# A change to a kernel

A Trainium2 kernel in Tile for eight cores. Each change is traced through the code before it is run; then its result is given, and at the end why.

## The inputs

From the reference program:

~~~python
kernel_name = 'mk_macaron_d1_jaxref_r8_dacf1b'
~~~

The reference program's inputs, by name, type and shape, before any split over the cores:

~~~text
L0_attn_x: bfloat16 [8, 512, 128]
L0_attn_Wq: bfloat16 [128, 128]
L0_attn_bq: bfloat16 [128]
L0_attn_Wk: bfloat16 [128, 128]
L0_attn_bk: bfloat16 [128]
L0_attn_Wv: bfloat16 [128, 128]
L0_attn_bv: bfloat16 [128]
L0_attn_Wo: bfloat16 [128, 128]
L0_attn_bo: bfloat16 [128]
L0_ffn_conv_w: bfloat16 [128, 128, 3]
L0_ffn_conv_b: bfloat16 [128]
L0_ffn_wqkv: bfloat16 [384, 128]
L0_ffn_bqkv: bfloat16 [384]
L0_ffn_wo: bfloat16 [128, 128]
L0_ffn_bo: bfloat16 [128]
L0_ffn_ln1_g: bfloat16 [128]
L0_ffn_ln1_b: bfloat16 [128]
L0_ffn_gate_w: bfloat16 [128, 8]
L0_ffn_gate_b: bfloat16 [8]
L0_ffn_w1: bfloat16 [8, 128, 512]
L0_ffn_b1: bfloat16 [8, 512]
L0_ffn_w2: bfloat16 [8, 512, 128]
L0_ffn_b2: bfloat16 [8, 128]
L0_ffn_ln2_g: bfloat16 [128]
L0_ffn_ln2_b: bfloat16 [128]
~~~

## The kernel

This version passes the check below.

~~~python
import heapq
import numpy as np
import ml_dtypes
import concourse.bass as bass
from concourse import mybir
F32 = mybir.dt.float32
BF16 = mybir.dt.bfloat16
ACT = mybir.ActivationFunctionType
OP = mybir.AluOpType
AX = mybir.AxisListType
ET = mybir.EngineType
P = 128
NT = 4
S = 512
D = 128
H = 16
HD = 8
E = 8
DFF = 512
EPS = 1e-5
SCALE = HD ** -0.5
CORES = [list(range(8))]
NBANK = 8
RES = 0
def input_shard_spec():
    return {"L0_attn_x": (("core_a", "core_b", "hbm"), None, None)}
def _consts():
    p = np.arange(P)
    ident = np.eye(P, dtype=np.float32)
    z = np.eye(P, dtype=np.float32)
    z[127, :127] = -1.0
    row0 = np.zeros((P, P), np.float32)
    row0[0:2, :] = 1.0
    onehot = np.zeros((P, E, P), np.float32)
    for e in range(E):
        onehot[e, e, 127] = 1.0
    bd = ((p[:, None] // HD) == (p[None, :] // HD)).astype(np.float32)
    rmask = (((p[:, None] // HD) % 4) == np.arange(4)[None, :]).astype(np.float32)
    mask4 = np.repeat(rmask[:, :, None], P, axis=2).reshape(P, 512)
    not127 = (p != 127).astype(np.float32)[:, None]
    is127 = (p == 127).astype(np.float32)[:, None]
    cb = np.concatenate([ident, mask4, z, row0, onehot.reshape(P, -1)], axis=1)
    cf = np.concatenate([bd, rmask, not127, is127], axis=1)
    return cb.astype(ml_dtypes.bfloat16), np.ascontiguousarray(cf)
class Val:
    def __init__(self, name, ps=False, t0=0.0):
        self.name, self.ps, self.t0 = name, ps, t0
        self.writers, self.readers = [], []
        self.bank = None
        self.rd_eng, self.rd_fin = None, 0.0
        self.left = 0
        self.ap = None
class Op:
    __slots__ = ("engs", "fn", "ins", "outs", "deps", "users", "prio", "idx", "start", "eng", "nleft", "bias", "rdy", "name")
LAT = {"PE": 260.0, "ACT": 190.0, "DVE": 135.0, "POOL": 110.0}
class Graph:
    def __init__(self):
        self.ops = []
        self.bias = 0.0
    def op(self, engs, fn, ins, outs, name=""):
        o = Op()
        o.engs, o.fn, o.ins, o.outs, o.name = engs, fn, list(ins), list(outs), name
        o.idx, o.bias, o.start = len(self.ops), self.bias, None
        o.deps, o.users = set(), []
        for v in ins:
            o.deps.update(v.writers)
            v.readers.append(o)
        o.rdy = max([v.t0 for v in ins], default=0.0)
        for v in outs:
            v.writers.append(o)
        self.ops.append(o)
        return o
    def schedule(self):
        ops = self.ops
        for o in ops:
            o.nleft = len(o.deps)
            for d in o.deps:
                d.users.append(o)
            for v in o.ins:
                if v.ps:
                    v.left += 1
        for o in reversed(ops):
            c = min(o.engs.values()) + min(LAT[e] for e in o.engs)
            o.prio = c + max([u.prio for u in o.users], default=0.0)
        for o in ops:
            o.prio += o.bias
        free = list(range(NBANK))
        engs = ["PE", "ACT", "DVE", "POOL"]
        busy = {e: 0.0 for e in engs}
        ready = {e: [] for e in engs}
        pend = []
        seq = 0
        ev = [0.0]
        def arrive(o):
            heapq.heappush(pend, (o.rdy, o.idx, o))
            heapq.heappush(ev, o.rdy)
        for o in ops:
            if o.nleft == 0:
                arrive(o)
        order = []
        release = []
        t = 0.0
        done = 0
        while done < len(ops):
            if not ev:
                raise RuntimeError("no progress: " + " ".join(o.name for e in engs for _, _, o in ready[e])[:500])
            t = heapq.heappop(ev)
            while release and release[0][0] <= t + 1e-9:
                _, b = heapq.heappop(release)
                free.append(b)
            while pend and pend[0][0] <= t + 1e-9:
                _, _, o = heapq.heappop(pend)
                for e in o.engs:
                    heapq.heappush(ready[e], (-o.prio, o.idx, o))
            for e in engs:
                if busy[e] > t + 1e-9:
                    continue
                skipped = []
                got = None
                avail = len(free)
                while ready[e]:
                    it = heapq.heappop(ready[e])
                    o = it[2]
                    if o.start is not None:
                        continue
                    hold = max([v.rd_fin for v in o.ins if v.ps and v.rd_eng not in (None, e)], default=0.0)
                    if hold > t + 1e-9:
                        heapq.heappush(ev, hold)
                        skipped.append(it)
                        continue
                    need = sum(1 for v in o.outs if v.ps and v.bank is None)
                    if need and need > avail:
                        skipped.append(it)
                        if need >= 4 and RES:
                            avail = -1
                        continue
                    got = o
                    break
                for it in skipped:
                    heapq.heappush(ready[e], it)
                if got is None:
                    continue
                o = got
                o.start, o.eng = t, e
                c = o.engs[e]
                for v in o.outs:
                    if v.ps and v.bank is None:
                        v.bank = free.pop(0)
                end = t + c
                busy[e] = end
                heapq.heappush(ev, end)
                fin = end + LAT[e]
                for v in o.ins:
                    if v.ps:
                        v.rd_eng, v.rd_fin = e, fin
                        v.left -= 1
                        if v.left == 0:
                            heapq.heappush(release, (end + 60.0, v.bank))
                            heapq.heappush(ev, end + 60.0)
                for u in o.users:
                    u.nleft -= 1
                    u.rdy = max(u.rdy, fin)
                    if u.nleft == 0:
                        arrive(u)
                order.append(o)
                done += 1
        self.makespan = max(busy.values())
        self.work = {e: sum(o.engs[o.eng] for o in ops if o.eng == e) for e in engs}
        order.sort(key=lambda o: (o.start, o.idx))
        return order
def dve(n, ptr=0, mode=1):
    return 66 + n / 0.96 / mode + 60 * ptr
def act(n, ptr=0, sb=False):
    return (93 if sb else 51) + n / 1.2 + 93 * ptr
def pool_tt(n):
    return 130 + 1.93 * n
def pool_ts(n):
    return 315 + 0.83 * n
MM = 68.0
class Builder:
    def __init__(self, tc, ins, outs):
        self.tc, self.nc, self.ins, self.outs = tc, tc.nc, ins, outs
        self.g = Graph()
        self.started = set()
    def mm(self, out, lhsT, rhs, start=True, stop=True):
        self.nc.tensor.matmul(out, lhsT, rhs, start=start, stop=stop, skip_group_check=True)
    def tr(self, out, in_):
        n = in_.shape[0]
        self.nc.tensor.transpose(out, in_, self.ident[0:n, 0:n])
    def bank(self, v, dtype=F32):
        b = self.banks[v.bank][:]
        return b.bitcast(BF16) if dtype == BF16 else b
    def first(self, v):
        if v in self.started:
            return False
        self.started.add(v)
        return True
    def ps(self, name):
        return Val(name, ps=True)
    def new(self, shape, dtype, name, bufs=4):
        return self.sp.tile(shape, dtype, name=name, tag=name, bufs=bufs)[:]
    def eng(self, o):
        return {"ACT": self.nc.scalar, "DVE": self.nc.vector, "POOL": self.nc.gpsimd}[o.eng]
    def op(self, engs, fn, ins, outs, name=""):
        return self.g.op(engs, fn, ins, outs, name)
    def evac(self, dst, dstv, src, srcv, n, bias=None, extra=(), dtype=F32, name="evac"):
        nc = self.nc
        def fn(o):
            d, s = dst(), src()
            if o.eng == "ACT":
                if bias is None:
                    nc.scalar.copy(d, s)
                else:
                    nc.scalar.activation(d, s, ACT.Identity, bias=bias())
            else:
                if bias is None:
                    nc.vector.tensor_copy(d, s)
                else:
                    nc.vector.tensor_scalar(d, s, bias(), None, OP.add)
        p = 0 if bias is None else 1
        self.op({"DVE": dve(n, p, 2 if dtype == BF16 else 1), "ACT": act(n, p)}, fn, [srcv, *extra], [dstv], name)
    def norm_stats(self, src, srcv):
        st = self.stt[self.sti % len(self.stt)]
        self.sti += 1
        box = {}
        v1, v2, v3 = Val("st"), Val("mv"), Val("rs")
        nc = self.nc
        self.op({"DVE": dve(D)}, lambda o: nc.vector.bn_stats(st[:, 0:6], src()), [srcv], [v1], "bnst")
        def aggr(o):
            box["mv"] = self.new([P, 2], F32, "mv", 8)
            nc.vector.bn_aggr(box["mv"], st[:])
        self.op({"DVE": 75}, aggr, [v1], [v2], "bnag")
        def pw(o):
            box["rs"] = self.new([P, 1], F32, "rs", 8)
            nc.gpsimd.tensor_tensor(box["rs"], box["mv"][:, 1:2], self.nhalf[:, 0:1], OP.pow)
        self.op({"POOL": 520}, pw, [v2], [v3], "pow")
        return box, v2, v3
    def ln_T(self, src, srcv, dst, dstv, sb=True):
        nc = self.nc
        box, v2, v3 = self.norm_stats(src, srcv)
        xv, tv = Val("xn"), self.ps("xnTp")
        def xn(o):
            box["xn"] = self.new([P, D], BF16, "xn")
            nc.vector.tensor_scalar(box["xn"], src(), box["mv"][:, 0:1], box["rs"], OP.subtract, OP.mult)
        self.op({"DVE": dve(D, 2, 1)}, xn, [srcv, v2, v3], [xv], "xn")
        self.op({"PE": MM}, lambda o: self.tr(self.bank(tv, BF16)[:, 0:128], box["xn"]), [xv, self.v_ident], [tv], "T")
        self.evac(dst, dstv, lambda: self.bank(tv, BF16)[:, 0:128], tv, 128, dtype=BF16)
    def load(self):
        nc, ins, w = self.nc, self.ins, self.wp
        cbn, cfn = _consts()
        cbd = nc.inline_tensor(cbn, name="constb")
        cfd = nc.inline_tensor(cfn, name="constf")
        T = lambda shape, dt, name: w.tile(shape, dt, name=name)
        self.x = T([P, NT, D], BF16, "x")
        xin = ins["L0_attn_x"].rearrange("b (t p) d -> p (b t) d", p=P)
        cb, cf = T([P, cbn.shape[1]], BF16, "cb"), T([P, cfn.shape[1]], F32, "cf")
        cw, wqkv = T([P, D, 3], BF16, "cw"), T([P, 3, D], BF16, "wqkv")
        rows, rows2, rows3 = T([4, P], BF16, "rows"), T([2, P], BF16, "rows2"), T([3, P], BF16, "rows3")
        bo2, wo = T([P, D], BF16, "bo2"), T([P, D], BF16, "wo")
        w1 = T([P, E, DFF], BF16, "w1")
        b1, gw, gb = T([P, DFF], BF16, "b1"), T([P, E], BF16, "gw"), T([P, E], BF16, "gb")
        b2, b2r, l1r = T([P, D], BF16, "b2"), T([8, D], BF16, "b2r"), T([8, D], BF16, "l1r")
        self.w2, aw = T([P, E, 4, D], BF16, "w2"), T([P, 4, D], BF16, "aw")
        nc.gpsimd.memset(b1[:], 0.0)
        nc.vector.memset(bo2[:], 0.0)
        nc.vector.memset(gb[:], 0.0)
        nc.vector.memset(b2[:], 0.0)
        def brow(name, key):
            t = T([P, D], BF16, name)
            nc.sync.dma_start(out=t[:], in_=ins[key][:].partition_broadcast(P))
            return t
        nc.sync.dma_start(out=self.x[:], in_=xin)
        nc.scalar.dma_start(out=wqkv[:], in_=ins["L0_ffn_wqkv"].rearrange("(a p) i -> p a i", p=P))
        nc.sync.dma_start(out=cb[:, 0:640], in_=cbd[:, 0:640])
        nc.scalar.dma_start(out=cw[:], in_=ins["L0_ffn_conv_w"][:, :, :])
        nc.sync.dma_start(out=rows[0:1, :], in_=ins["L0_ffn_conv_b"][:].unsqueeze(0))
        nc.sync.dma_start(out=rows[1:4, :], in_=ins["L0_ffn_bqkv"].rearrange("(a i) -> a i", a=3))
        for i, n in enumerate(["L0_ffn_ln1_g", "L0_ffn_ln1_b"]):
            nc.scalar.dma_start(out=rows2[i:i + 1, :], in_=ins[n][:].unsqueeze(0))
        nc.scalar.preload_act_table(ACT.Exp)
        nc.sync.dma_start(out=cb[:, 640:], in_=cbd[:, 640:])
        for i in range(2):
            nc.sync.dma_start(out=w1[:, 2 * i:2 * i + 2, :], in_=ins["L0_ffn_w1"][2 * i:2 * i + 2].rearrange("e d f -> d e f"))
        nc.sync.dma_start(out=b1[0:8, :], in_=ins["L0_ffn_b1"][:, :])
        for i in range(2, 4):
            nc.sync.dma_start(out=w1[:, 2 * i:2 * i + 2, :], in_=ins["L0_ffn_w1"][2 * i:2 * i + 2].rearrange("e d f -> d e f"))
        nc.sync.dma_start(out=wo[:], in_=ins["L0_ffn_wo"][:, :])
        nc.sync.dma_start(out=bo2[0:1, :], in_=ins["L0_ffn_bo"][:].unsqueeze(0))
        nc.sync.dma_start(out=bo2[1:2, :], in_=ins["L0_ffn_conv_b"][:].unsqueeze(0))
        nc.sync.dma_start(out=gw[:], in_=ins["L0_ffn_gate_w"][:, :])
        nc.sync.dma_start(out=gb[0:1, :], in_=ins["L0_ffn_gate_b"][:].unsqueeze(0))
        self.g1_b = brow("g1_b", "L0_ffn_ln1_g")
        for i in range(4):
            nc.sync.dma_start(out=self.w2[:, 2 * i:2 * i + 2], in_=ins["L0_ffn_w2"][2 * i:2 * i + 2].rearrange("e (c f) d -> f e c d", f=P))
        nc.sync.dma_start(out=b2r[:], in_=ins["L0_ffn_b2"][:, :])
        nc.sync.dma_start(out=l1r[:], in_=ins["L0_ffn_ln1_b"][:].partition_broadcast(8))
        self.g2_b = brow("g2_b", "L0_ffn_ln2_g")
        self.b2ln_b = brow("b2ln_b", "L0_ffn_ln2_b")
        nc.sync.dma_start(out=cf[:], in_=cfd[:, :])
        for i, k in enumerate(["L0_attn_Wq", "L0_attn_Wk", "L0_attn_Wv", "L0_attn_Wo"]):
            nc.sync.dma_start(out=aw[:, i, :], in_=ins[k][:, :])
        for i, n in enumerate(["L0_attn_bq", "L0_attn_bk", "L0_attn_bv"]):
            nc.sync.dma_start(out=rows3[i:i + 1, :], in_=ins[n][:].unsqueeze(0))
        self.abo_b = brow("abo_b", "L0_attn_bo")
        self.aWo = aw[:, 3, :]
        self.ident = cb[:, 0:128]
        self.mask4 = cb[:, 128:640].rearrange("p (j t) -> p j t", j=4)
        self.zmat = cb[:, 640:768]
        self.row0 = cb[:, 768:896]
        self.onehot = cb[:, 896:896 + E * P].rearrange("p (e m) -> p e m", e=E)
        self.bd, self.rmask = cf[:, 0:128], cf[:, 128:132]
        self.not127, self.is127 = cf[:, 132:133], cf[:, 133:134]
        V = lambda n, t: Val(n, t0=t)
        self.v_ident, self.v_cf, self.v_cb2 = V("ident", 3600), V("cf", 20000), V("cb2", 6000)
        self.v_x = V("x", 2700)
        self.nhalf = T([P, 4], F32, "nhalf")
        nc.gpsimd.memset(self.nhalf[:], -0.5)
        self.stt = [T([P, 9], F32, f"stt{i}") for i in range(8)]
        self.sti = 0
        for t in self.stt:
            nc.gpsimd.memset(t[:, 6:8], 0.0)
            nc.gpsimd.memset(t[:, 8:9], EPS * D)
        self.xnT = [T([P, S + 2], BF16, f"xnT{i}") for i in range(2)]
        for t in self.xnT:
            nc.vector.memset(t[:, 0:1], 0.0)
            nc.vector.memset(t[:, S + 1:S + 2], 0.0)
        self.vaug = [T([P, NT, H, HD + 1], BF16, f"vaug{i}") for i in range(2)]
        for t in self.vaug:
            nc.vector.memset(t[:, :, :, HD:HD + 1], 1.0)
        self.ppad = [T([P, P], BF16, f"ppad{i}") for i in range(4)]
        for t in self.ppad:
            nc.vector.memset(t[:], 0.0)
        self.awm = T([P, 3, 4, D], BF16, "awm")
        nc.gpsimd.memset(self.awm[:], 0.0)
        self.v_p = [Val(f"ppad{i}") for i in range(4)]
        g = self.g
        g.bias = 40000.0
        self.cwT, self.wqkvT = T([P, 3, D], BF16, "cwT"), T([P, 3, D], BF16, "wqkvT")
        self.v_cwT, self.v_wqkvT, self.v_cols, self.v_cols2, self.v_cols3 = Val("cwT"), Val("wqkvT"), Val("cols"), Val("cols2"), Val("cols3")
        vcw, vqkv, vrows, vrows2, vrows3 = V("cw", 3600), V("wqkv", 3300), V("rows", 5000), V("rows2", 4500), V("rows3", 22000)
        def tgroup(srcs, srcv, dst, dstv, n, name):
            pv = self.ps(name)
            def fn(o):
                for k, s in enumerate(srcs):
                    self.tr(self.bank(pv, BF16)[:, 128 * k:128 * k + s.shape[0]], s)
            self.op({"PE": MM * len(srcs)}, fn, [srcv, self.v_ident], [pv], name)
            self.evac(lambda: dst, dstv, lambda: self.bank(pv, BF16)[:, 0:n], pv, n, dtype=BF16)
        tgroup([wqkv[:, k, :] for k in range(3)], vqkv, self.wqkvT[:].rearrange("p a b -> p (a b)"), self.v_wqkvT, 384, "wqkvTp")
        self.gT, self.v_gT = T([P, 3, 3 * D], BF16, "gT"), [Val(f"gT{k}") for k in range(3)]
        for k in range(3):
            pg = self.ps("gTp")
            self.op({"PE": 390}, lambda o, k=k, pg=pg: self.mm(self.bank(pg)[:, 0:384], cw[:, :, k], self.wqkvT[:].rearrange("p a b -> p (a b)")),
                    [vcw, self.v_wqkvT], [pg], "gTp")
            self.evac(lambda k=k: self.gT[:, k, :], self.v_gT[k], lambda pg=pg: self.bank(pg)[:, 0:384], pg, 384)
        self.cols, self.cols2, self.cols3 = T([P, 4], F32, "cols"), T([P, 2], F32, "cols2"), T([P, 3], F32, "cols3")
        tgroup([rows[:, :]], vrows, self.cols[:], self.v_cols, 4, "colsp")
        cbc, v_cbc, pbb = T([P, 1], BF16, "cbc"), Val("cbc"), self.ps("bbp")
        self.op({"DVE": 80}, lambda o: nc.vector.tensor_copy(cbc[:], self.cols[:, 0:1]), [self.v_cols], [v_cbc], "cbc")
        def bbfn(o):
            for a in range(3):
                self.mm(self.bank(pbb)[:, a:a + 1], self.wqkvT[:, a, :], cbc[:])
        self.op({"PE": 120}, bbfn, [v_cbc, self.v_wqkvT], [pbb], "bbp")
        self.bqkv, self.v_bqkv = T([P, 3], F32, "bqkv"), Val("bqkv")
        self.op({"DVE": 80}, lambda o: nc.vector.tensor_tensor(self.bqkv[:], self.bank(pbb)[:, 0:3], self.cols[:, 1:4], OP.add),
                [pbb, self.v_cols], [self.v_bqkv], "bqkv")
        g.bias = 10000.0
        tgroup([cw[:, :, k] for k in range(3)], vcw, self.cwT[:].rearrange("p a b -> p (a b)"), self.v_cwT, 384, "cwTp")
        tgroup([rows2[:, :]], vrows2, self.cols2[:], self.v_cols2, 2, "cols2p")
        g.bias = 0.0
        tgroup([rows3[:, :]], vrows3, self.cols3[:], self.v_cols3, 3, "cols3p")
        self.c = {n: self.cols2[:, i:i + 1] for i, n in enumerate(["g1", "b1"])}
        self.c.update({n: self.cols3[:, i:i + 1] for i, n in enumerate(["aq", "ak", "av"])})
        self.woT = T([P, D], BF16, "woT")
        self.v_woT = Val("woT")
        tgroup([wo[:, :]], V("wo", 10000), self.woT[:], self.v_woT, 128, "woTp")
        bvc = T([P, 1], BF16, "bvc")
        vbvc, pv = Val("bvc"), self.ps("bop")
        self.op({"DVE": 80}, lambda o: nc.vector.tensor_copy(bvc[:], self.bqkv[:, 2:3]), [self.v_bqkv], [vbvc], "bvc")
        def bofn(o):
            self.mm(self.bank(pv)[:, 0:128], bvc[:].broadcast_to([P, P]), self.woT[:], True, False)
            self.mm(self.bank(pv)[:, 0:128], self.row0, bo2[:], False, True)
        self.op({"PE": 150}, bofn, [vbvc, self.v_woT, self.v_cb2, V("bo2", 11000)], [pv], "bop")
        self.bo, self.v_bo = T([P, D], BF16, "bo"), Val("bo")
        self.evac(lambda: self.bo[:], self.v_bo, lambda: self.bank(pv)[:, 0:128], pv, 128)
        self.mT, v_mT = T([P, P], BF16, "mT"), Val("mT")
        self.op({"DVE": 200}, lambda o: nc.vector.tensor_scalar(self.mT[:], self.zmat, self.c["g1"], None, OP.mult), [self.v_cb2, self.v_cols2], [v_mT])
        v_mT2 = Val("mT2")
        self.op({"DVE": 80}, lambda o: nc.vector.tensor_copy(self.mT[:, 127:128], self.c["b1"]), [v_mT, self.v_cols2], [v_mT2])
        self.gp, self.v_gp = T([P, E], BF16, "gp"), Val("gp")
        pgp = self.ps("gpp")
        def gfn(o):
            b = self.bank(pgp)[:, 0:E]
            self.mm(b, self.mT[:], gw[:, :], True, False)
            self.mm(b, self.onehot[:, 0, :], gb[:, :], False, True)
        self.op({"PE": 80}, gfn, [v_mT2, V("gw", 11500)], [pgp])
        self.evac(lambda: self.gp[:], self.v_gp, lambda: self.bank(pgp)[:, 0:E], pgp, E)
        self.w1p, self.v_w1p = T([P, E, DFF], BF16, "w1p"), [Val(f"w1p{e}") for e in range(E)]
        for e in range(E):
            pw1 = self.ps("w1pp")
            vw1 = V(f"w1{e}", 7500 + 450 * e)
            def wfn(o, e=e, pw1=pw1):
                self.mm(self.bank(pw1), self.mT[:], w1[:, e, :], True, False)
                self.mm(self.bank(pw1), self.onehot[:, e, :], b1[:, :], False, True)
            self.op({"PE": 500}, wfn, [v_mT2, vw1], [pw1], "w1p")
            self.evac(lambda e=e: self.w1p[:, e, :], self.v_w1p[e], lambda pw1=pw1: self.bank(pw1), pw1, 512)
        self.b2, self.v_b2 = b2, Val("b2")
        self.op({"POOL": 400}, lambda o: nc.gpsimd.tensor_tensor(b2[0:8, :], b2r[:], l1r[:], OP.add), [V("b2r", 19000)], [self.v_b2])
        self.v_w2 = [V(f"w2{e}", 14000 + 750 * e) for e in range(E)]
        self.v_g1 = V("g1b", 12500)
        self.g2h, self.b2h, self.v_g2h, self.v_b2h = T([P, D], F32, "g2h"), T([P, D], F32, "b2h"), Val("g2h"), Val("b2h")
        vg2 = V("g2", 20000)
        self.op({"POOL": pool_ts(128)}, lambda o: nc.gpsimd.tensor_scalar(self.g2h[:], self.g2_b[:], 0.5, 0.0, OP.mult, OP.add), [vg2], [self.v_g2h])
        self.op({"POOL": pool_ts(128)}, lambda o: nc.gpsimd.tensor_scalar(self.b2h[:], self.b2ln_b[:], 0.5, 0.0, OP.mult, OP.add), [vg2], [self.v_b2h])
        self.v_awm = Val("awm")
        vaw = V("aw", 21000)
        for i in range(3):
            for r in range(4):
                def afn(o, i=i, r=r):
                    nc.gpsimd.tensor_copy(self.awm[:, i, r, :].rearrange("p (q r d) -> p q r d", q=4, r=4)[:, :, r, :],
                                          aw[:, i, :].rearrange("p (q r d) -> p q r d", q=4, r=4)[:, :, r, :])
                self.op({"POOL": 340}, afn, [vaw], [self.v_awm])
        self.v_abo = V("abo", 22500)
    def qkv(self, i, t):
        nc = self.nc
        a, b = 128 * t, 128 * t + 128
        near = [self.v_xnT[i][u] for u in (t - 1, t, t + 1) if 0 <= u < NT]
        pq, pkv = self.ps("q"), self.ps("kv")
        def qfn(o):
            for k in range(3):
                self.mm(self.bank(pq)[:, 0:128], self.gT[:, k, 0:128], self.xnT[i][:, a + k:b + k], k == 0, k == 2)
        def kvfn(o):
            bk = self.bank(pkv)
            for k in range(3):
                self.mm(bk[:, 0:128], self.gT[:, k, 128:256], self.xnT[i][:, a + k:b + k], k == 0, k == 2)
            for k in range(3):
                self.mm(bk[:, 128:256], self.xnT[i][:, a + k:b + k], self.gT[:, k, 256:384], k == 0, k == 2)
        self.op({"PE": 3 * MM}, qfn, near + self.v_gT, [pq], "q")
        self.op({"PE": 6 * MM}, kvfn, near + self.v_gT, [pkv], "kv")
        def mfn(o):
            nc.vector.scalar_tensor_tensor(self.qm[i][:, :, a:b], self.bank(pq)[:, 0:128].unsqueeze(1).broadcast_to([P, 4, P]), self.bqkv[:, 0:1],
                                           self.mask4, OP.add, OP.mult)
        self.op({"DVE": dve(512, 1)}, mfn, [pq, self.v_ident, self.v_bqkv], [self.v_q[i][t]], "qmask")
        self.evac(lambda: self.kT[i][:, a:b], self.v_k[i][t], lambda: self.bank(pkv)[:, 0:128], pkv, 128, bias=lambda: self.bqkv[:, 1:2], extra=[self.v_bqkv])
        self.evac(lambda: self.vaug[i][:, t, :, 0:HD], self.v_v[i][t], lambda: self.bank(pkv)[:, 128:256].rearrange("p (h d) -> p h d", h=H), pkv, 128)
    def pair(self, i, cv, q, kt):
        nc = self.nc
        sv = [self.ps("s") for _ in range(4)]
        def sfn(o):
            for j in range(4):
                for g in range(4):
                    self.mm(self.bank(sv[g])[:, 128 * j:128 * j + 128], self.kT[i][32 * g:32 * g + 32, 128 * kt:128 * kt + 128],
                            self.qm[i][32 * g:32 * g + 32, j, 128 * q:128 * q + 128])
        self.op({"PE": 490}, sfn, [self.v_q[i][q], self.v_k[i][kt]], sv, "S")
        for g in range(4):
            box = {}
            pv = Val("pr")
            def efn(o, g=g, box=box):
                box["p"] = self.new([P, 4, P], BF16, "pr", 12)
                nc.scalar.activation(box["p"].rearrange("p b c -> p (b c)"), self.bank(sv[g]), ACT.Exp, scale=SCALE)
            self.op({"ACT": act(512)}, efn, [sv[g]], [pv], "exp")
            def avfn(o, g=g, box=box):
                c = self.bank(cv)[:, 0:H * (HD + 1)].rearrange("p (h d) -> p h d", h=H)
                for j in range(4):
                    h = 4 * g + j
                    self.mm(c[:, h, :], box["p"][:, j, :], self.vaug[i][:, kt, h, :], self.first(cv), False)
            self.op({"PE": 104}, avfn, [pv, self.v_v[i][kt]], [cv], "AV")
    def normalize(self, cv):
        nc = self.nc
        box = {}
        rv, nv, tv, ov = Val("rc"), Val("cn"), self.ps("cxTp"), Val("cxT")
        box["cnv"] = nv
        c = lambda: self.bank(cv)[:, 0:H * (HD + 1)].rearrange("p (h d) -> p h d", h=H)
        def rfn(o):
            box["rc"] = self.new([P, H], F32, "rc")
            nc.vector.reciprocal(box["rc"], c()[:, :, HD])
        self.op({"DVE": 200}, rfn, [cv], [rv], "recip")
        def nfn(o):
            box["cn"] = self.new([P, H, HD], BF16, "cn")
            nc.vector.tensor_tensor(box["cn"], c()[:, :, 0:HD], box["rc"].unsqueeze(2).broadcast_to([P, H, HD]), OP.mult)
        self.op({"DVE": dve(128)}, nfn, [cv, rv], [nv], "cn")
        self.op({"PE": MM}, lambda o: self.tr(self.bank(tv, BF16)[:, 0:128], box["cn"].rearrange("p h d -> p (h d)")), [nv], [tv], "T")
        def dst():
            box["cxT"] = self.new([P, P], BF16, "cxT")
            return box["cxT"]
        self.evac(dst, ov, lambda: self.bank(tv, BF16)[:, 0:128], tv, 128, dtype=BF16)
        return box, ov
    def post(self, i, t, cbox, cxv, xres, xresv, out, outv):
        nc = self.nc
        box = {}
        rv = self.ps("r")
        def pre(o):
            r = self.bank(rv)[:, 0:128]
            self.mm(r, self.ident, self.bo[:], True, False)
            for k in range(3):
                self.mm(r, self.xnT[i][:, 128 * t + k:128 * t + 128 + k], self.cwT[:, k, :], False, False)
        self.op({"PE": 4 * MM}, pre, [cbox["cnv"], self.v_cwT, self.v_bo], [rv], "res")
        self.op({"PE": MM}, lambda o: self.mm(self.bank(rv)[:, 0:128], cbox["cxT"], self.woT[:], False, True), [cxv, self.v_woT], [rv], "out")
        r = lambda: self.bank(rv)[:, 0:128]
        sbx, v2, v3 = self.norm_stats(r, rv)
        xhv, tv, xtv = Val("xh"), self.ps("xhTp"), Val("xhT")
        def xh(o):
            box["xh"] = self.new([P, D], BF16, "xh")
            nc.vector.tensor_scalar(box["xh"], r(), sbx["mv"][:, 0:1], sbx["rs"], OP.subtract, OP.mult)
        self.op({"DVE": dve(D, 2)}, xh, [rv, v2, v3], [xhv], "xh")
        self.op({"PE": MM}, lambda o: self.tr(self.bank(tv, BF16)[:, 0:128], box["xh"]), [xhv], [tv], "T")
        def xt(o):
            box["xhT"] = self.new([P, P], BF16, "xhT")
            nc.vector.tensor_scalar(box["xhT"], self.bank(tv, BF16)[:, 0:128], self.not127, self.is127, OP.mult, OP.add)
        self.op({"DVE": dve(D, 2, 2)}, xt, [tv, self.v_cf], [xtv], "xhT")
        xgv = Val("xg")
        def xg(o):
            box["xg"] = self.new([P, D], BF16, "xg")
            self.eng(o).tensor_tensor(box["xg"], box["xh"], self.g1_b[:], OP.mult)
        self.op({"POOL": pool_tt(128)}, xg, [xhv, self.v_g1], [xgv], "xg")
        lv, mxv, exv, rsv, ppv = self.ps("lg"), Val("mx"), Val("ex"), Val("rsm"), Val("pp")
        lg = lambda: self.bank(lv)[:, 0:E]
        self.op({"PE": 30}, lambda o: self.mm(lg(), box["xhT"], self.gp[:]), [xtv, self.v_gp], [lv], "gate")
        def mx(o):
            box["mx"] = self.new([P, 1], F32, "mx")
            nc.vector.tensor_reduce(out=box["mx"], in_=lg(), op=OP.max, axis=AX.X, negate=True)
        self.op({"DVE": 75}, mx, [lv], [mxv], "gmax")
        def ex(o):
            box["ex"] = self.new([P, E], F32, "ex")
            box["sm"] = self.new([P, 1], F32, "sm")
            nc.scalar.activation(box["ex"], lg(), ACT.Exp, bias=box["mx"], accum_out=box["sm"])
        self.op({"ACT": 245}, ex, [lv, mxv], [exv], "gexp")
        def rs(o):
            box["rsm"] = self.new([P, 1], F32, "rsm")
            nc.vector.reciprocal(box["rsm"], box["sm"])
        self.op({"DVE": 75}, rs, [exv], [rsv], "grec")
        pp = self.ppad[t]
        self.op({"DVE": 133}, lambda o: nc.vector.tensor_scalar(pp[:, 0:E], box["ex"], box["rsm"], None, OP.mult), [exv, rsv], [ppv], "pp")
        xev = [Val("xe0"), Val("xe1")]
        for hh in range(2):
            bv = self.ps("pb")
            def bfn(o, hh=hh, bv=bv):
                for e in range(4):
                    self.mm(self.bank(bv)[:, 128 * e:128 * e + 128], pp[:, 4 * hh + e:4 * hh + e + 1].broadcast_to([P, P]), self.ident)
            self.op({"PE": 4 * MM}, bfn, [ppv, self.v_ident], [bv], "pb")
            def xe(o, hh=hh, bv=bv):
                box[f"xe{hh}"] = self.new([P, 4, P], BF16, f"xe{hh}")
                nc.vector.tensor_tensor(box[f"xe{hh}"], self.bank(bv).rearrange("p (e t) -> p e t", e=4),
                                        box["xhT"].unsqueeze(1).broadcast_to([P, 4, P]), OP.mult)
            self.op({"DVE": dve(512)}, xe, [bv, xtv], [xev[hh]], "xe")
        pTp, pTv, yv = self.ps("pTp"), Val("pT"), self.ps("y")
        self.op({"PE": MM}, lambda o: self.tr(self.bank(pTp, BF16)[:, 0:128], pp[:]), [ppv], [pTp], "T")
        def pdst():
            box["pT"] = self.new([P, P], BF16, "pT")
            return box["pT"]
        self.evac(pdst, pTv, lambda: self.bank(pTp, BF16)[:, 0:128], pTp, 128, dtype=BF16)
        y = lambda: self.bank(yv)[:, 0:128]
        hvs = []
        for e in range(E):
            zv, hv = self.ps("z"), Val("h")
            def zfn(o, e=e, zv=zv):
                for c in range(4):
                    self.mm(self.bank(zv)[:, 128 * c:128 * c + 128], self.w1p[:, e, 128 * c:128 * c + 128], box[f"xe{e // 4}"][:, e % 4, :])
            self.op({"PE": 4 * MM}, zfn, [xev[e // 4], self.v_w1p[e]], [zv], "z")
            def hfn(o, e=e, zv=zv):
                box[f"h{e}"] = self.new([P, 4, P], BF16, "h", 10)
                hf = box[f"h{e}"].rearrange("p c t -> p (c t)")
                if o.eng == "ACT":
                    nc.scalar.activation(hf, self.bank(zv), ACT.Relu)
                else:
                    nc.vector.tensor_scalar(hf, self.bank(zv), 0.0, None, OP.max)
            self.op({"DVE": dve(512), "ACT": act(512)}, hfn, [zv], [hv], "relu")
            def yfn(o, e=e):
                for c in range(4):
                    self.mm(y(), box[f"h{e}"][:, c, :], self.w2[:, e, c, :], self.first(yv), False)
            self.op({"PE": 4 * MM}, yfn, [hv, self.v_w2[e]], [yv], "y")
        def yres(o):
            self.mm(y(), self.ident, box["xg"], self.first(yv), False)
            self.mm(y(), box["pT"], self.b2[:], False, False)
        self.op({"PE": 2 * MM}, yres, [xgv, pTv, self.v_b2], [yv], "yres")
        sb2, w2v, w3v = self.norm_stats(y, yv)
        t1v, xbv = Val("t1"), Val("xb")
        def xb(o):
            box["xb"] = self.new([P, D], F32, "xb")
            nc.gpsimd.tensor_tensor(box["xb"], xres(), self.b2h[:], OP.add)
        self.op({"POOL": pool_tt(128)}, xb, [xresv, self.v_b2h], [xbv], "xb")
        def t1(o):
            box["t1"] = self.new([P, D], F32, "t1")
            nc.vector.scalar_tensor_tensor(box["t1"], y(), sb2["mv"][:, 0:1], self.g2h[:], OP.subtract, OP.mult)
        self.op({"DVE": dve(128, 1)}, t1, [yv, w2v, self.v_g2h], [t1v], "t1")
        self.op({"DVE": dve(128, 1)}, lambda o: nc.vector.scalar_tensor_tensor(out(), box["t1"], sb2["rs"], box["xb"], OP.mult, OP.add),
                [t1v, w3v, xbv], [outv], "x2")
    def dilated(self, t, x2, x2v, x3, x3v):
        nc = self.nc
        box = {}
        xbv, xTv = Val("xb3"), Val("xT")
        def xb(o):
            box["xb"] = self.new([P, D], F32, "xb3")
            nc.gpsimd.tensor_tensor(box["xb"], x2(), self.abo_b[:], OP.add)
        self.op({"POOL": pool_tt(128)}, xb, [x2v, self.v_abo], [xbv], "xb3")
        def xTd():
            box["xT"] = self.new([P, 32, 4], BF16, "xT")
            return box["xT"].rearrange("p s r -> p (s r)")
        self.ln_T(x2, x2v, xTd, xTv)
        pv = self.ps("dqkv")
        def qfn(o):
            for a in range(3):
                for r in range(4):
                    self.mm(self.bank(pv)[:, 32 * a:32 * a + 32], self.awm[:, a, r, :], box["xT"][:, :, r], r == 0, r == 3)
        self.op({"PE": 12 * 26}, qfn, [xTv, self.v_awm], [pv], "dqkv")
        qv, vv, prv, sv = Val("dq"), Val("dv"), Val("dpr"), self.ps("dsc")
        def qd():
            box["q"] = self.new([P, 32], F32, "dq")
            return box["q"]
        def vd():
            box["v"] = self.new([P, 32], F32, "dv")
            return box["v"]
        self.evac(qd, qv, lambda: self.bank(pv)[:, 0:32], pv, 32, bias=lambda: self.c["aq"], extra=[self.v_cols3])
        self.evac(vd, vv, lambda: self.bank(pv)[:, 64:96], pv, 32, bias=lambda: self.c["av"], extra=[self.v_cols3])
        def pr(o):
            box["pr"] = self.new([P, 32], F32, "dpr")
            nc.vector.scalar_tensor_tensor(box["pr"], self.bank(pv)[:, 32:64], self.c["ak"], box["q"], OP.add, OP.mult)
        self.op({"DVE": dve(32, 1)}, pr, [pv, qv], [prv], "dpr")
        self.op({"PE": 120}, lambda o: self.mm(self.bank(sv)[:, 0:32], self.bd, box["pr"]), [prv, self.v_cf], [sv], "dS")
        sc = lambda: self.bank(sv)[:, 0:32].rearrange("p (n s) -> p n s", n=2)
        mv, dv, ev, smv, rcv, rmv, atv, aTv = (Val(n) for n in ["dmx", "ddf", "dex", "dsm", "drc", "drm", "dat", "daT"])
        def mx(o):
            box["mx"] = self.new([P, 2], F32, "dmx")
            nc.vector.tensor_reduce(out=box["mx"], in_=sc(), op=OP.max, axis=AX.X)
        self.op({"DVE": 100}, mx, [sv], [mv], "dmx")
        def df(o):
            box["df"] = self.new([P, 2, 16], F32, "ddf")
            nc.vector.tensor_tensor(box["df"], sc(), box["mx"].unsqueeze(2).broadcast_to([P, 2, 16]), OP.subtract)
        self.op({"DVE": 100}, df, [sv, mv], [dv], "ddf")
        def ex(o):
            box["ex"] = self.new([P, 2, 16], F32, "dex")
            nc.scalar.activation(box["ex"].rearrange("p n s -> p (n s)"), box["df"].rearrange("p n s -> p (n s)"), ACT.Exp, scale=SCALE)
        self.op({"ACT": act(32, 0, True)}, ex, [dv], [ev], "dex")
        def sm(o):
            box["sm"] = self.new([P, 2], F32, "dsm")
            nc.vector.tensor_reduce(out=box["sm"], in_=box["ex"], op=OP.add, axis=AX.X)
        self.op({"DVE": 100}, sm, [ev], [smv], "dsm")
        def rc(o):
            box["rc"] = self.new([P, 2], F32, "drc")
            nc.vector.reciprocal(box["rc"], box["sm"])
        self.op({"DVE": 81}, rc, [smv], [rcv], "drc")
        def rm(o):
            box["rm"] = self.new([P, 2, 4], F32, "drm")
            nc.vector.tensor_tensor(box["rm"], box["rc"].unsqueeze(2).broadcast_to([P, 2, 4]), self.rmask.unsqueeze(1).broadcast_to([P, 2, 4]), OP.mult)
        self.op({"DVE": 78}, rm, [rcv, self.v_cf], [rmv], "drm")
        def at(o):
            box["at"] = self.new([P, 2, 16], F32, "dat")
            self.eng(o).tensor_tensor(box["at"], box["v"].rearrange("p (n s) -> p n s", n=2), box["ex"], OP.mult)
        self.op({"POOL": pool_tt(32)}, at, [vv, ev], [atv], "dat")
        def aT(o):
            box["aT"] = self.new([P, 2, 16, 4], BF16, "daT")
            nc.vector.tensor_tensor(box["aT"], box["at"].unsqueeze(3).broadcast_to([P, 2, 16, 4]),
                                    box["rm"].unsqueeze(2).broadcast_to([P, 2, 16, 4]), OP.mult)
        self.op({"DVE": dve(128)}, aT, [atv, rmv], [aTv], "daT")
        ov = self.ps("dout")
        self.op({"PE": MM}, lambda o: self.mm(self.bank(ov)[:, 0:128], box["aT"].rearrange("p n s r -> p (n s r)"), self.aWo), [aTv], [ov], "dout")
        self.op({"DVE": dve(128)}, lambda o: nc.vector.tensor_tensor(x3, self.bank(ov)[:, 0:128], box["xb"], OP.add), [ov, xbv], [x3v], "x3")
    def send(self, t):
        nc = self.nc
        inc = self.cc.remote_dma_broadcast_einops(self.every[t][:], self.mine[t][:], remote_sem=self.cc.sems[t], repeat="R p f -> S p R f")
        self.cc.wait_inc(self.cc.sems[t], inc, acquire=[self.every[t][:]])
        nc.sync.dma_start(out=self.outs[0][:, 128 * t:128 * t + 128, :].rearrange("r p d -> p r d"), in_=self.every[t][:])
    def build(self):
        tc, nc = self.tc, self.nc
        with tc.sbuf_pool(name="w", bufs=1) as self.wp, tc.sbuf_pool(name="sp", bufs=4) as self.sp, \
                tc.psum_pool(name="pb", bufs=1) as pb:
            w = self.wp
            self.banks = [pb.tile([P, 512], F32, name=f"bank{i}") for i in range(NBANK)]
            warm = w.tile([P, 512], BF16, name="warm")
            nc.vector.memset(warm[:], 0.0)
            self.load()
            for i in range(8):
                self.mm(self.banks[7][:], warm[:, 0:128], warm[:])
            T = lambda n, shape, dt: [w.tile(shape, dt, name=f"{n}{i}") for i in range(2)]
            self.kT = T("kT", [P, S], BF16)
            self.qm = T("qm", [P, 4, S], BF16)
            VV = lambda n: [[Val(f"{n}{i}{t}") for t in range(NT)] for i in range(2)]
            self.v_xnT, self.v_k, self.v_q, self.v_v = VV("xnT"), VV("k"), VV("q"), VV("v")
            x2 = [w.tile([P, D], F32, name=f"x2_{t}") for t in range(NT)]
            x3 = [w.tile([P, D], F32, name=f"x3_{t}") for t in range(NT)]
            v2, v3, vo = ([Val(f"{n}{t}") for t in range(NT)] for n in ("x2", "x3", "out"))
            g = self.g
            BB = 1500.0
            xt = lambda i, t: self.xnT[i][:, 1 + 128 * t:129 + 128 * t]
            g.bias = 30000.0
            for t in range(NT):
                self.ln_T(lambda t=t: self.x[:, t, :], self.v_x, lambda t=t: xt(0, t), self.v_xnT[0][t])
            for t in range(NT):
                self.qkv(0, t)
            for t in range(NT):
                g.bias = -BB * t
                cv = self.ps("ctx")
                for kt in range(NT):
                    self.pair(0, cv, t, kt)
                cbox, cxv = self.normalize(cv)
                self.post(0, t, cbox, cxv, lambda t=t: self.x[:, t, :], self.v_x, lambda t=t: x2[t][:], v2[t])
                self.dilated(t, lambda t=t: x2[t][:], v2[t], x3[t][:], v3[t])
                self.ln_T(lambda t=t: x3[t][:], v3[t], lambda t=t: xt(1, t), self.v_xnT[1][t])
            for t in range(NT):
                g.bias = 0.0
                self.qkv(1, t)
            for t in range(NT):
                g.bias = -BB * t
                cv = self.ps("ctx")
                for kt in range(NT):
                    self.pair(1, cv, t, kt)
                cbox, cxv = self.normalize(cv)
                self.post(1, t, cbox, cxv, lambda t=t: x3[t][:], v3[t], lambda t=t: self.mine[t][:], vo[t])
                g.op({"POOL": 80}, lambda o, t=t: self.send(t), [vo[t]], [], "send")
            mine = [w.tile([P, D], BF16, name=f"mine{t}") for t in range(NT)]
            every = [w.tile([P, 8, D], BF16, name=f"every{t}") for t in range(NT)]
            order = g.schedule()
            print("estimate", g.makespan, {k: int(v) for k, v in g.work.items()}, len(order))
            with tc.collective(replica_groups=CORES, shared_outs=[t[:] for t in every], sems=NT) as cc:
                self.cc, self.mine, self.every = cc, mine, every
                with tc.manual_schedule(engines={ET.PE, ET.Activation, ET.DVE, ET.Pool}):
                    for o in order:
                        o.fn(o)
def kernel(tc, ins, outs):
    Builder(tc, ins, outs).build()
~~~

## The check

Each version is built for the chip and then run in the instruction-level simulator with its race detector on. The run must end, and the outputs must be finite and agree with the reference within bounds. A version can fail by a data race, a semaphore race, a deadlock, NaN or inf, wrong values, a read of memory that it has not written, or a refusal by the build. The simulator fills memory that was never written with NaN and refuses most reads of bytes that still belong to an earlier tile. Tile gives a tile its slot at its first write; tiles of one tag take their slots in the order in which the code first writes them, while other ready work may be reordered; a deadlock over slots is found when the kernel is built.

## Change 1, to the kernel above

~~~diff
--- before.py
+++ after.py
@@ -21,7 +21,7 @@
 SCALE = HD ** -0.5
 CORES = [list(range(8))]
 NBANK = 8
-RES = 0
+RES = 1
 def input_shard_spec():
     return {"L0_attn_x": (("core_a", "core_b", "hbm"), None, None)}
 def _consts():
@@ -679,7 +679,7 @@
             x3 = [w.tile([P, D], F32, name=f"x3_{t}") for t in range(NT)]
             v2, v3, vo = ([Val(f"{n}{t}") for t in range(NT)] for n in ("x2", "x3", "out"))
             g = self.g
-            BB = 1500.0
+            BB = 0.0
             xt = lambda i, t: self.xnT[i][:, 1 + 128 * t:129 + 128 * t]
             g.bias = 30000.0
             for t in range(NT):
~~~

### Trace

1. Hunks.
 - Hunk 1: `RES = 0` becomes `RES = 1`. In `schedule()`, an op that needs 4 or more banks and cannot have them now sets `avail = -1`. Only `S` has `need` of 4, and it sits on PE.
 - Hunk 2: `BB = 1500.0` becomes `0.0`. The per-tile offset `g.bias = -BB * t` is gone from both attention layers. No shape, semaphore or tile tag is edited; what changes is the order of `o.fn(o)` calls, the bank of each `Val` and, for ops that may run on DVE or ACT, `o.eng`.

2. Does bank reuse become unsafe? Every bank access is traced on `self.banks[v.bank][:]`, and a bank is freed only when `v.left == 0`, after the last reader was placed. The order is sorted by `(o.start, o.idx)`, so the next writer is traced later. Tile orders accesses of one tile across engines, which closes races and PSUM collisions.

3. Can `first(cv)` be disturbed? `self.started` is filled when functions are run, so the first AV emitted gets `start=True` in any order. That closes the accumulation flags. The ctx bank holds one group, as does a y bank.

4. Priorities with BB = 0. `o.prio` is cost plus latency plus the largest user priority, and then the bias. S is followed by exp, then AV, so S outranks the AV of its own tile by at least 490+260+exp cost. Across t, the tails are the same: layer-0 x3 feeds `qkv(1, ...)`, whose k feeds every layer-1 S. So S(0,t,kt) is equal for all t, and S of tile 3 outranks AV of tile 0. Before the change, tile t was held back by 1500t.

5. What does the new reservation do to the first AV of a ctx? It has `v.bank is None`, so `need = 1`. If a ready S was popped ahead with fewer than 4 banks free, then `avail` is -1 and `1 > -1` skips that AV. If 4 banks are free, S itself is taken. Hence the first AV of any ctx can be placed only while no S is ready on PE.

6. First trips, once q and k exist. S(0,0) takes 4 banks, S(0,1) takes 4 more if they are free. Four exps of 51 + 512/1.2 = 478 ns release four banks. At one, two or three free banks, the AV is blocked by the next ready S; at four free banks that S takes them. PE therefore walks through S after S, and ACT through four exps for each.

7. Could a gap let ctx 0 in while some k tile is still missing? It may: the first exp result comes about 1400 ns after S starts, and qkv evacuations might be late. Then AVs of tile 0 have `need = 0` and flow. That does not help ctx 1. S(1,*), S(2,*) and S(3,*) are 12 ops, ready soon after q and k thanks to the 30000 bias, and all outrank AV of tile 1. Seven banks still allow an S every four exps. The gap would have to recur for every tile, which nothing here arranges.

8. Does the tag `pr` stand this? `box["p"] = self.new([P, 4, P], BF16, "pr", 12)` gives 12 slots, that is three pairs. The model scheduler tracks banks only, not SBUF slots, so it emits the fourth pair's exps freely. Each p is read by its AV alone. With tile 1 blocked, S(1,0..3) alone make 16 exps before its first AV.

9. Follow the thirteenth outstanding exp. Its write needs the slot of whichever held p is released first, whose release needs that p's AV on PE. `manual_schedule` fixes the PE order, and there more S ops stand before that AV. Those S ops write banks which this exp and its followers on ACT must read first. ACT waits for PE's AV, PE waits at S for ACT: a cycle over slots, found at build.

10. Might `schedule()` itself stop with "no progress" first? Layer-0 z and T ops outrank layer-1 S, so they are not blocked by it. In layer 0, once the S ops are exhausted the reservation vanishes. Four ctx leave four banks for S or the post ops. No certain stall appears there.

11. Other tags: `h` has 10 slots and `cn`, `xh` and `xe` 4 each. The interleaving of four equal tiles strains these as well, but that comes later than `pr`.

12. Weighing: races and wrong values are closed by tracked tiles and late flags. The exps running far ahead of the AVs follow from steps 4 to 6 on nearly any timing, and exceed 12 slots. The forecast is a slot deadlock on `pr`, reported while the kernel is built.

Verdict before the run: it deadlocks (chance of passing: 8 in 100).

### Result

The version deadlocked.

~~~text
concourse.bass_interp.DeadlockException: Deadlock detected!
Tile pr_471 (needed by I-472, InstActivation from kernel.py::459) is waiting for a slot of tag 'pr' (without tag= or offset=, a tile's tag is its name) of pool 'sp' (bufs=12); all of that tag's slots are held by pr_398, pr_417, pr_419, pr_421, pr_423, pr_441, pr_443, pr_445, pr_447, pr_465, pr_467, pr_469.
If the tiles on a line above must be live at the same time, raise bufs= for their tag or give some of them another tag.
Core 0, ins I-490, InstActivation from kernel.py::459 deadlocked waiting for instruction I-472, InstActivation from kernel.py::459 to start in instruction I-490
Core 0, ins I-492, InstActivation from kernel.py::459 deadlocked waiting for instruction I-490, InstActivation from kernel.py::459 to start in instruction I-492
Core 0, ins I-497, InstMatmult from kernel.py::186 deadlocked waiting for instruction I-472, InstActivation from kernel.py::459 to complete in instruction I-497
Core 0, ins I-498, InstMatmult from kernel.py::186 deadlocked waiting for instruction I-490, InstActivation from kernel.py::459 to complete in instruction I-498
Core 0, ins I-498, InstMatmult from kernel.py::186 deadlocked waiting for instruction I-497, InstMatmult from kernel.py::186 to start in instruction I-498
Core 0, ins I-499, InstMatmult from kernel.py::186 deadlocked waiting for instruction I-498, InstMatmult from kernel.py::186 to start in instruction I-499
Core 0, ins I-500, InstMatmult from kernel.py::186 deadlocked waiting for instruction I-494, InstActivation from 
~~~

## Trying a fix

Steps 8 and 9 found it: pr_471, written by exp I-472, is the thirteenth live tile against bufs=12, and matmul I-497 waits for I-472. The message is cut after I-499. schedule() must count slots before placing S, and z for step 11's `h`, keeping both hunks.

~~~diff
--- before.py
+++ after.py
@@ -23,4 +23,6 @@
 NBANK = 8
 RES = 1
+SLOTS = {"S": (4, 12), "z": (1, 10)}
+FREES = {"AV": "S", "y": "z"}
 def input_shard_spec():
     return {"L0_attn_x": (("core_a", "core_b", "hbm"), None, None)}
@@ -102,4 +104,5 @@
         t = 0.0
         done = 0
+        live = {k: 0 for k in SLOTS}
         while done < len(ops):
             if not ev:
@@ -129,4 +132,7 @@
                         skipped.append(it)
                         continue
+                    if o.name in SLOTS and live[o.name] + SLOTS[o.name][0] > SLOTS[o.name][1]:
+                        skipped.append(it)
+                        continue
                     need = sum(1 for v in o.outs if v.ps and v.bank is None)
                     if need and need > avail:
@@ -143,4 +149,8 @@
                 o = got
                 o.start, o.eng = t, e
+                if o.name in SLOTS:
+                    live[o.name] += SLOTS[o.name][0]
+                if o.name in FREES:
+                    live[FREES[o.name]] -= 1
                 c = o.engs[e]
                 for v in o.outs:
~~~

An S is placed only with at most 8 `pr` slots owed, so the AVs that free its slots precede it on PE; z and y match for 10 `h` slots. A held S reserves no banks, so a first AV can enter. Long-lived banks number about one per tile, four in all, leaving four for S. The other four-buffer tags hold one tile each. The risks are a "no progress" stall or a miscounted tag; both seem small. Chance of passing: 88 in 100.

The patched version gave wrong values.

~~~text
AssertionError: relative error 5.679097e-02 > 2e-2
assert 0.0567909710461681 < 0.02
~~~

### A second try, on top of the first

The slot deadlock is gone; the first cause held, and an order fault that it hid shows. The message gives only 5.679097e-02 against 2e-2, so the source is likely one of two orders that BB = 1500.0 used to keep. "res" writes its bank with start=True and needs bo; "out" adds to it, yet has no edge from "res". With RES = 1 the bias-0 "bop" waits behind S, so "out" can come first and "res" erases it. Also, norm_stats deals eight `stt` tiles round: in layer 0, post of tiles 0 and 2 both take 4 and 5, tiles 1 and 3 take 0 and 1. With BB = 0.0 a second "bnst" may precede the first "bnag". A repair needs an edge from "res" to "out" and one tile for each of the 4 + 16 + 8 = 28 calls, at no cost to either hunk.

~~~diff
--- before.py
+++ after.py
@@ -326,5 +326,5 @@
         self.nhalf = T([P, 4], F32, "nhalf")
         nc.gpsimd.memset(self.nhalf[:], -0.5)
-        self.stt = [T([P, 9], F32, f"stt{i}") for i in range(8)]
+        self.stt = [T([P, 9], F32, f"stt{i}") for i in range(28)]
         self.sti = 0
         for t in self.stt:
@@ -504,6 +504,7 @@
             for k in range(3):
                 self.mm(r, self.xnT[i][:, 128 * t + k:128 * t + 128 + k], self.cwT[:, k, :], False, False)
-        self.op({"PE": 4 * MM}, pre, [cbox["cnv"], self.v_cwT, self.v_bo], [rv], "res")
-        self.op({"PE": MM}, lambda o: self.mm(self.bank(rv)[:, 0:128], cbox["cxT"], self.woT[:], False, True), [cxv, self.v_woT], [rv], "out")
+        prev = Val("pre")
+        self.op({"PE": 4 * MM}, pre, [cbox["cnv"], self.v_cwT, self.v_bo], [rv, prev], "res")
+        self.op({"PE": MM}, lambda o: self.mm(self.bank(rv)[:, 0:128], cbox["cxT"], self.woT[:], False, True), [cxv, self.v_woT, prev], [rv], "out")
         r = lambda: self.bank(rv)[:, 0:128]
         sbx, v2, v3 = self.norm_stats(r, rv)
~~~

"out" can no longer be placed before the matmul that opens its bank, and no statistics tile is rewritten between "bnst" and "bnag". The twenty added tiles hold 36 bytes a partition each before padding, so space is no concern. The new edge leads from an earlier op to a later one and adds no cycle. What remains is the risk of a third pair of ops that shares a buffer without an edge; none is seen. Chance of passing: 86 in 100.

The patched version passed the check.

The run confirms that the build completes and the values agree, with `RES = 1` and `BB = 0.0` kept; the patched version was not run on a chip. The edge and the 28 tiles were never run apart, so neither is proven alone. The edge also raises the priority of "res" by 68 + 260 = 328, so the placed order may differ in more than that pair. The slot counts can hold back S and z ops. "hold one tile each" is wrong: `xn` can hold four at the start. That `BB = 1500.0` kept both orders is inferred from the first version's pass; its order was not printed.

## Why change 1 failed

The rule for the deadlock comes from the code and the message: `schedule()` counts banks but not SBUF slots, while `manual_schedule` fixes its order. An S outranks an AV of any tile in its layer by 490 + 260 + 477.7 + 190, about 1418; a bias step of 1500 let AV of tile t outrank S of tile t+1 by about 82.

The build of the version with change 1 stops while the instructions are being ordered, so no program exists and nothing reaches a chip.

The wrong values bear out a second rule. `Graph.op` draws edges only from the writers of an op's `ins`. Two writers of one value get no edge, and neither does the reuse of a shared tile. Tile keeps the order it is handed, so the detector has no race to report when that order is wrong. Which of the two missing orders gave the wrong values was not separated.

The trace in hindsight. Steps 4, 8 and 9 decided the deadlock: equal S priorities, 12 `pr` slots, then an S on PE ahead of the freeing AV. Step 7 rests on a guess about timing ("nothing here arranges"). Steps 5 and 6 lean on the `RES` reservation; the patched version keeps it, and whether `BB = 0.0` alone would deadlock is not run. The trace did not compare the 1418 margin with the removed 1500. Step 11's other tags were not seen to fail, and `h` is now counted too. Step 3 is false where it says "That closes the accumulation flags": "res" and "out" pass fixed flags and do not use `first`. Step 2 covers tracked tiles, but not whether the `stt` tiles that `norm_stats` shares are written and read in the right order, so step 12 closed wrong values too early.

To carry over. When a change alters priorities in a hand-made scheduler that models banks but not SBUF slots, compare the producer-over-consumer priority margin with the bias removed, and count how many tiles of each tag can be outstanding against its `bufs`. Then look for pairs of ops that share a bank or a tile with no edge between them: only the old schedule may have kept them in order.
